# A change to a kernel

A Trainium2 kernel in raw Bass. Each change is traced through the code before it is run; then its result is given, and at the end why.

## The inputs

The reference program's inputs, by name, type and shape:

~~~text
x: float32 [32, 256, 256]
ctx_1024: float32 [32, 256, 256]
itok_Bx1xSx1_0_63: int32 [32, 1, 256, 1]
L0_attn_Wq: float32 [256, 1024]
L0_attn_Wk: float32 [256, 256]
L0_attn_Wv: float32 [256, 256]
L0_attn_Wo: float32 [1024, 256]
L0_xattn_ln_q_w: float32 [256]
L0_xattn_ln_q_b: float32 [256]
L0_xattn_w_q: float32 [256, 256]
L0_xattn_b_q: float32 [256]
L0_xattn_ln_k_w: float32 [256]
L0_xattn_ln_k_b: float32 [256]
L0_xattn_w_k: float32 [256, 256]
L0_xattn_b_k: float32 [256]
L0_xattn_ln_v_w: float32 [256]
L0_xattn_ln_v_b: float32 [256]
L0_xattn_w_v: float32 [256, 256]
L0_xattn_b_v: float32 [256]
L0_xattn_ln_o_w: float32 [256]
L0_xattn_ln_o_b: float32 [256]
L0_xattn_w_o: float32 [256, 256]
L0_xattn_b_o: float32 [256]
L0_ffn_w_gate: float32 [1024, 256]
L0_ffn_w_up: float32 [1024, 256]
L0_ffn_w_down: float32 [256, 1024]
~~~

## The kernel

This version passes the check below. Parts that the changes do not touch are left out, as marked.

~~~python
from contextlib import ExitStack
import numpy as np
import concourse.bass as bass
from concourse import mybir
ALU = mybir.AluOpType
ACT = mybir.ActivationFunctionType
F32 = mybir.dt.float32
BF16 = mybir.dt.bfloat16
F32R = mybir.dt.float32r
I32 = mybir.dt.int32
AX_X = mybir.AxisListType.X
P = 128
B, L, D = 32, 256, 256
TT = L // P
KT = D // P
H, KV, HD = 16, 4, 64
PAIRS = H // 2
XH, XD = 16, 16
WIN = 64
XT = 4
INNER = 1024
IC = INNER // P
MAGIC = 12582912.0
BIG = 1.0e30
EPS = 1e-5
SLOTS = 4
FACTOR = (1.0, 2.0 ** -1, 2.0 ** -4, 2.0 ** -5)
HEAD_ORDER = [8 * (j // 4) + j % 4 + 4 * c for j in range(PAIRS) for c in range(2)]
HALVES = [XD * h + d for h in range(XH) for d in (*range(0, XD, 2), *range(1, XD, 2))]
COUNT = dict(
# ... lines 31 to 43 left out
BANKS = dict(K=3, V=3, Q=3, kT=4, qT=4, O=4, W=4, T=2, TX=3, G=5, U=6, NX=7, QX=7, QXT=7, KV=7, KXT=7, OX=7, BX=7,
             NO=7, PO=7, XQ=7, HT=7, D=7)
SCORES = (0, 1)
XSCORES = (5, 6)
LAST_BANKS = {("KV", 0): 0, ("KV", 1): 1, ("KXT",): 0, ("NX",): 4, ("QX",): 2, ("QXT",): 4, ("OX", 0): 2, ("OX", 1): 2, ("BX", 0): 0, ("BX", 1): 1,
# ... lines 49 to 51 left out
LAST_XSCORES = (0, 1)
RAW = 8
BODY = {
# ... lines 55 to 99 left out
HEAD = {
# ... lines 101 to 177 left out
    "act": [
# ... lines 179 to 191 left out
        (1, 'T', 13), (0, 'SX', 3), (0, 'TX', 3, 0), (1, 'T', 14), (2, 'qT', 1), (0, 'TX', 3, 1), (2, 'S', 0),
        (0, 'OX', 1), (1, 'T', 15), (2, 'S', 1), (2, 'Q', 0, 2), (1, 'O', 3), (2, 'T', 0), (2, 'Q', 1, 2), (0, 'NO'),
        (2, 'T', 1), (2, 'S', 2), (0, 'X2'), (2, 'T', 2), (2, 'V'), (3, 'X'), (2, 'qT', 2), (2, 'T', 3), (2, 'S', 3),
        (1, 'NX'), (2, 'O', 0), (2, 'T', 4), (0, 'G', 0), (2, 'T', 5), (2, 'S', 4), (0, 'G', 1), (2, 'T', 6),
# ... lines 196 to 199 left out
        (1, 'SX', 3), (1, 'TX', 3, 0), (2, 'T', 14), (3, 'qT', 1), (1, 'TX', 3, 1), (3, 'S', 0), (1, 'OX', 1),
        (2, 'T', 15), (3, 'S', 1), (3, 'Q', 0, 2), (0, 'out'), (2, 'O', 3), (3, 'T', 0), (3, 'Q', 1, 2), (1, 'NO'),
        (3, 'T', 1), (3, 'S', 2), (1, 'X2'), (3, 'qT', 2), (3, 'V'), (3, 'T', 2), (4, 'X'), (3, 'T', 3), (3, 'S', 3),
        (2, 'NX'), (3, 'O', 0), (3, 'T', 4), (1, 'G', 0), (3, 'T', 5), (3, 'S', 4), (1, 'G', 1), (3, 'T', 6),
# ... lines 204 to 208 left out
    "pool": [
# ... lines 210 to 218 left out
        (1, 'X1'), (3, 'K'), (1, 'QX'), (3, 'Q', 0, 1), (2, 'R', 8), (2, 'R', 9), (2, 'R', 10), (2, 'R', 11),
        (3, 'Q', 1, 1), (2, 'C'), (0, 'HS', 0), (0, 'HS', 1), (2, 'R', 12), (2, 'R', 13), (2, 'R', 14), (2, 'R', 15),
        (0, 'ZS'), (3, 'R', 0), (2, 'CS'), (3, 'R', 1), (3, 'R', 2), (3, 'Q', 0, 2), (1, 'OS'), (3, 'Q', 1, 2), (1, 'FS'),
        (2, 'YS'), (3, 'R', 3), (3, 'R', 4), (3, 'R', 5), (1, 'QN'), (4, 'X'), (3, 'R', 6), (3, 'R', 7), (2, 'KV', 1),
        (4, 'K'), (2, 'X1'), (2, 'QX'), (3, 'R', 8), (3, 'R', 9), (4, 'Q', 0, 1), (3, 'R', 10), (1, 'HS', 0),
        (4, 'Q', 1, 1), (0, 'prep', 8),
    ],
}
TAIL = {
# ... lines 228 to 232 left out
    "pe": [
        (28, 'HT', 1), (31, 'S', 0), (31, 'qT', 1), (29, 'TX', 3, 0), (28, 'D', 1), (29, 'TX', 3, 1), (30, 'T', 15),
        (31, 'S', 1), (29, 'OX', 1), (31, 'Q', 0, 2), (29, 'BX', 0), (30, 'O', 3), (31, 'T', 0), (29, 'BX', 1),
        (31, 'Q', 1, 2), (29, 'NO'), (31, 'T', 1), (31, 'S', 2), (29, 'PO'), (30, 'W', 1), (30, 'KV', 0), (31, 'qT', 2),
        (31, 'T', 2), (31, 'V'), (30, 'KV', 1), (31, 'T', 3), (31, 'S', 3), (31, 'O', 0), (29, 'XQ'), (31, 'T', 4),
        (30, 'NX'), (31, 'T', 5), (31, 'S', 4), (29, 'G', 0), (29, 'U', 0), (30, 'QX'), (31, 'qT', 3), (29, 'G', 1),
        (29, 'U', 1), (31, 'T', 6), (30, 'KXT'), (29, 'G', 2), (31, 'T', 7), (31, 'S', 5), (29, 'U', 2), (31, 'O', 1),
        (31, 'T', 8), (29, 'G', 3), (29, 'U', 3), (30, 'QXT'), (31, 'T', 9), (31, 'S', 6), (30, 'SX', 0), (31, 'W', 0),
        (31, 'T', 10), (30, 'TX', 0, 0), (30, 'SX', 1), (30, 'TX', 0, 1), (31, 'T', 11), (31, 'S', 7), (30, 'TX', 1, 0),
        (30, 'SX', 2), (31, 'O', 2), (30, 'TX', 1, 1), (29, 'HT', 0), (30, 'SX', 3), (30, 'OX', 0), (30, 'TX', 2, 0),
        (31, 'T', 12), (29, 'D', 0), (30, 'TX', 2, 1), (29, 'HT', 1), (30, 'TX', 3, 0), (29, 'D', 1), (30, 'TX', 3, 1),
        (30, 'OX', 1), (31, 'KV', 0), (31, 'T', 13), (30, 'BX', 0), (31, 'T', 14), (31, 'KV', 1), (30, 'BX', 1),
        (31, 'T', 15), (30, 'NO'), (31, 'O', 3), (30, 'PO'), (31, 'KXT'), (31, 'W', 1), (31, 'fill', 3, 5), (30, 'XQ'),
        (31, 'NX'), (31, 'fill', 3, 6), (30, 'G', 0), (30, 'U', 0), (31, 'QX'), (30, 'G', 1), (31, 'fill', 3, 12),
        (31, 'QXT'), (30, 'U', 1), (31, 'fill', 3, 3), (31, 'SX', 0), (31, 'fill', 2, 12), (31, 'SX', 1), (31, 'TX', 0, 0),
        (31, 'TX', 0, 1), (30, 'G', 2), (30, 'U', 2), (31, 'SX', 2), (31, 'TX', 1, 0), (31, 'TX', 1, 1), (30, 'G', 3),
        (30, 'U', 3), (31, 'SX', 3), (31, 'OX', 0), (31, 'TX', 2, 0), (31, 'TX', 2, 1), (31, 'fill', 7, 4), (31, 'TX', 3, 0),
        (31, 'TX', 3, 1), (31, 'OX', 1), (30, 'HT', 0), (31, 'BX', 0), (31, 'BX', 1), (31, 'fill', 5, 4), (31, 'NO'),
        (30, 'D', 0), (30, 'HT', 1), (31, 'PO'), (30, 'D', 1), (31, 'fill', 5, 42), (31, 'XQ'), (31, 'fill', 3, 2),
        (31, 'G', 0), (31, 'U', 0), (31, 'G', 1), (31, 'U', 1), (31, 'fill', 3, 8), (31, 'G', 2), (31, 'U', 2),
        (31, 'fill', 3, 8), (31, 'G', 3), (31, 'U', 3), (31, 'fill', 3, 16), (31, 'HT', 0), (31, 'fill', 3, 8), (31, 'D', 0),
        (31, 'fill', 3, 8), (31, 'HT', 1), (31, 'fill', 5, 4), (31, 'D', 1),
    ],
    "dve": [
        (29, 'SX', 3), (30, 'CS'), (28, 'D', 0), (30, 'R', 15), (31, 'kT'), (28, 'HT', 1), (31, 'S', 0), (30, 'mask'),
        (28, 'D', 1), (28, 'ZS'), (31, 'qT', 1), (31, 'R', 0), (31, 'R', 1), (31, 'S', 1), (31, 'R', 2), (29, 'BX', 0),
        (31, 'Q', 0, 2), (29, 'BX', 1), (29, 'OS'), (30, 'O', 3), (29, 'NO'), (31, 'S', 2), (31, 'Q', 1, 2), (29, 'PO'),
        (29, 'FS'), (30, 'W', 1), (31, 'R', 3), (31, 'R', 4), (31, 'R', 5), (30, 'KV', 0), (29, 'QN'), (31, 'qT', 2),
        (29, 'QC'), (30, 'KV', 1), (31, 'S', 3), (31, 'R', 6), (29, 'XQ'), (30, 'YS'), (31, 'O', 0), (30, 'NX'),
        (31, 'R', 7), (31, 'S', 4), (29, 'U', 0), (30, 'QX'), (29, 'U', 1), (31, 'qT', 3), (30, 'KXT'), (31, 'R', 8),
        (31, 'R', 9), (29, 'HS', 0), (29, 'U', 2), (31, 'S', 5), (30, 'QXT'), (29, 'U', 3), (31, 'O', 1), (31, 'S', 6),
        (31, 'R', 10), (31, 'R', 11), (31, 'R', 12), (30, 'SX', 0), (31, 'W', 0), (29, 'HS', 1), (30, 'SX', 1), (31, 'S', 7),
        (29, 'HC', 0), (30, 'SX', 2), (29, 'HT', 0), (29, 'HC', 1), (31, 'R', 13), (31, 'R', 14), (31, 'R', 15),
        (30, 'SX', 3), (31, 'CS'), (29, 'D', 0), (29, 'HT', 1), (29, 'D', 1), (29, 'ZS'), (31, 'mask'), (31, 'O', 2),
        (31, 'KV', 0), (30, 'BX', 0), (30, 'BX', 1), (31, 'KV', 1), (30, 'OS'), (30, 'NO'), (31, 'O', 3), (30, 'PO'),
        (30, 'FS'), (31, 'KXT'), (30, 'QN'), (30, 'QC'), (31, 'W', 1), (31, 'YS'), (30, 'XQ'), (31, 'NX'), (30, 'U', 0),
        (31, 'QX'), (31, 'QXT'), (30, 'U', 1), (31, 'SX', 0), (30, 'HS', 0), (31, 'SX', 1), (31, 'TX', 0, 1), (30, 'U', 2),
        (31, 'SX', 2), (31, 'TX', 1, 1), (30, 'U', 3), (31, 'SX', 3), (31, 'TX', 2, 1), (30, 'HC', 0), (30, 'HS', 1),
        (31, 'TX', 3, 1), (30, 'HT', 0), (31, 'BX', 0), (31, 'BX', 1), (31, 'OS'), (30, 'HC', 1), (31, 'NO'), (30, 'D', 0),
        (30, 'HT', 1), (31, 'PO'), (31, 'FS'), (30, 'D', 1), (30, 'ZS'), (31, 'X2'), (31, 'QN'), (31, 'QC'), (31, 'XQ'),
        (31, 'U', 0), (31, 'U', 1), (31, 'HS', 0), (31, 'U', 2), (31, 'U', 3), (31, 'HC', 0), (31, 'HS', 1), (31, 'HT', 0),
        (31, 'HC', 1), (31, 'D', 0), (31, 'HT', 1), (31, 'D', 1), (31, 'ZS'), (31, 'out'),
    ],
    "act": [
        (29, 'TX', 1, 1), (29, 'SX', 2), (29, 'OX', 0), (29, 'TX', 2, 0), (30, 'T', 13), (31, 'kT'), (29, 'TX', 2, 1),
        (29, 'SX', 3), (29, 'TX', 3, 0), (30, 'T', 14), (31, 'qT', 1), (29, 'TX', 3, 1), (31, 'S', 0), (29, 'OX', 1),
        (30, 'T', 15), (31, 'S', 1), (31, 'Q', 0, 2), (30, 'O', 3), (31, 'T', 0), (28, 'out'), (29, 'NO'), (31, 'Q', 1, 2),
        (31, 'T', 1), (31, 'S', 2), (29, 'X2'), (31, 'qT', 2), (31, 'V'), (31, 'T', 2), (31, 'T', 3), (31, 'S', 3),
        (31, 'O', 0), (31, 'T', 4), (30, 'NX'), (29, 'G', 0), (31, 'T', 5), (31, 'S', 4), (29, 'G', 1), (31, 'qT', 3),
        (31, 'T', 6), (31, 'C'), (29, 'G', 2), (31, 'T', 7), (31, 'O', 1), (31, 'T', 8), (29, 'G', 3), (31, 'S', 5),
        (31, 'T', 9), (31, 'S', 6), (30, 'SX', 0), (30, 'TX', 0, 0), (31, 'T', 10), (30, 'TX', 0, 1), (30, 'SX', 1),
        (31, 'T', 11), (30, 'TX', 1, 0), (31, 'S', 7), (30, 'TX', 1, 1), (30, 'SX', 2), (30, 'OX', 0), (30, 'TX', 2, 0),
        (30, 'SX', 3), (30, 'TX', 2, 1), (30, 'TX', 3, 0), (30, 'TX', 3, 1), (31, 'O', 2), (31, 'T', 12), (30, 'OX', 1),
        (31, 'T', 13), (31, 'T', 14), (31, 'T', 15), (30, 'NO'), (31, 'O', 3), (29, 'out'), (30, 'X2'), (31, 'NX'),
        (30, 'G', 0), (30, 'G', 1), (31, 'SX', 0), (31, 'TX', 0, 0), (31, 'SX', 1), (30, 'G', 2), (31, 'TX', 1, 0),
        (31, 'SX', 2), (30, 'G', 3), (31, 'OX', 0), (31, 'TX', 2, 0), (31, 'SX', 3), (31, 'TX', 3, 0), (31, 'OX', 1),
        (31, 'NO'), (30, 'out'), (31, 'G', 0), (31, 'G', 1), (31, 'G', 2), (31, 'G', 3),
    ],
    "pool": [
        (30, 'R', 11), (30, 'R', 12), (28, 'HS', 1), (30, 'R', 13), (30, 'R', 14), (30, 'C'), (30, 'R', 15), (31, 'R', 0),
        (31, 'R', 1), (31, 'R', 2), (28, 'ZS'), (30, 'CS'), (31, 'Q', 0, 2), (29, 'OS'), (31, 'Q', 1, 2), (29, 'FS'),
        (31, 'R', 3), (31, 'R', 4), (31, 'R', 5), (29, 'QN'), (31, 'R', 6), (30, 'YS'), (30, 'KV', 1), (30, 'X1'),
        (31, 'R', 7), (31, 'R', 8), (31, 'R', 9), (30, 'QX'), (31, 'R', 10), (31, 'R', 11), (31, 'C'), (29, 'HS', 0),
        (29, 'HS', 1), (31, 'R', 12), (31, 'R', 13), (31, 'R', 14), (31, 'R', 15), (31, 'CS'), (29, 'ZS'), (30, 'OS'),
        (31, 'KV', 1), (30, 'FS'), (30, 'QN'), (31, 'YS'), (31, 'X1'), (30, 'HS', 0), (30, 'HS', 1), (31, 'OS'), (31, 'FS'),
        (30, 'ZS'), (31, 'HS', 0), (31, 'ZS'),
    ],
}
P_WIDE, P_BIAS, P_CENTRED, P_CROSSED, PRE_DVE = 4, 14, 38, 43, 56
EMPTIED = {
    ("K",): ("rot_prod", 1), ("V",): ("v_ready", 0),
    ("Q", 0, 1): ("rot_prod", 2), ("Q", 1, 1): ("rot_prod", 3), ("Q", 0, 2): ("rot_prod", 4), ("Q", 1, 2): ("rot_prod", 5),
    ("kT",): ("k_ready", 0), ("W", 0): ("y_half", 0), ("W", 1): ("y_ready", 0), ("NX",): ("yT_ready", 0), ("QX",): ("qx_prod", 0), ("QXT",): ("qxT_ready", 0),
    ("load_xT",): ("x_lo", 0), ("load_ctxT",): ("c_lo", 0), ("KXT",): ("kxT_ready", 0), ("NO",): ("noT_ready", 0),
    ("PO",): ("y2_ready", 0), ("XQ",): ("xqT_ready", 0),
}
EMPTIED["prep", 5] = ("w_mean", 0)
EMPTIED.update({("qT", u): ("q_ready", u) for u in range(4)})
EMPTIED.update({("O", u): ("oT_ready", u) for u in range(4)})
EMPTIED.update({("S", p): ("s_neg", 4 * p + 3) for p in range(PAIRS)})
EMPTIED.update({("T", n): ("pT_ready", n) for n in range(H)})
# ... lines 314 to 316 left out
EMPTIED.update({("BX", q): ("o_ready", q) for q in range(TT)})
EMPTIED.update({("G", n): ("gate_ready", n) for n in range(4)})
EMPTIED.update({("U", n): ("h_ready", n) for n in range(4)})
EMPTIED.update({("HT", t): ("hqT_ready", t) for t in range(TT)})
EMPTIED.update({("D", t): ("y3_ready", t) for t in range(TT)})
EMPTIED.update({("KV", t): ("vx_ready", t) for t in range(TT)})
def home(batch, kind, *args):
    return LAST_BANKS.get((kind, *args), BANKS.get(kind)) if batch == B - 1 else BANKS.get(kind)
def xscores(batch):
    return LAST_XSCORES if batch == B - 1 else XSCORES
def holds(batch, kind, args, bank):
    if kind in ("SX", "S"):
        return bank in (xscores(batch) if kind == "SX" else SCORES)
    return bank == (RAW if kind in ("load_xT", "load_ctxT") else home(batch, kind, *args))
FILL = max(x[0] for steps in BODY.values() for x in steps) + 1
def order(engine):
    return HEAD[engine] + [(it - lag, *step) for it in range(FILL, B) for lag, *step in BODY[engine]] + TAIL[engine]
def freed(sem, bank, steps, n):
    for batch, *step in reversed(steps[:n]):
        if holds(batch, step[0], step[1:], bank) or (step == ["prep", 5] and bank == 7):
            if batch == B - 1 and step[0] == "TX":
                _, s, e = step
                return (sem["pTx_last"], s + 1) if e else (sem["pTx_ready"], batch * COUNT["pTx_ready"] + s + 1)
            name, k = EMPTIED[tuple(step)]
            return sem[name], batch * COUNT[name] + k + 1
    return sem["begun"], 1
def build(nc, a, out):
    with ExitStack() as ctx:
        def sb(name, shape, dt=F32):
            return ctx.enter_context(nc.sbuf_tensor(name, shape, dt))
        sem = {name: ctx.enter_context(nc.semaphore(name)) for name in COUNT}
        sem["pTx_last"] = ctx.enter_context(nc.semaphore("pTx_last"))
        sem["begun"] = ctx.enter_context(nc.semaphore("begun"))
        first_loaded = [ctx.enter_context(nc.semaphore(f"first{i}_loaded")) for i in range(3)]
        tables_loaded = [ctx.enter_context(nc.semaphore(f"{n}_loaded")) for n in ("rope", "alibi")]
        gb_loaded = ctx.enter_context(nc.semaphore("gb_loaded"))
        w_split = ctx.enter_context(nc.semaphore("w_split"))
        w_rounded = ctx.enter_context(nc.semaphore("w_rounded"))
        crossed_rounded = ctx.enter_context(nc.semaphore("crossed_rounded"))
        w_sums = ctx.enter_context(nc.semaphore("w_sums"))
        later_loaded = [ctx.enter_context(nc.semaphore(f"{n}_loaded")) for n in ("crossed", "wo", "ternary")]
        pool_consts = ctx.enter_context(nc.semaphore("pool_consts"))
        pre_dve = ctx.enter_context(nc.semaphore("pre_dve"))
        waits_passed = ctx.enter_context(nc.semaphore("waits_passed"))
        pre_pe = ctx.enter_context(nc.semaphore("pre_pe"))
        wo_split = ctx.enter_context(nc.semaphore("wo_split"))
        kx_cleared = ctx.enter_context(nc.semaphore("kx_cleared"))
        psum = [ctx.enter_context(nc.psum_tensor(f"bank{i}", [P, 512], F32)) for i in range(8)]
        def at(name, batch, k=0):
            count = batch * COUNT[name] + k + 1
            return (sem[name], count) if count > 0 else (sem["begun"], 1)
        def landed(name, batch):
            return at(name, batch, COUNT[name] - 1)
        QKV = (2 * KV + H) * HD
        w_hi = sb("w_hi", [P, KT, QKV], F32R)
# ... lines 372 to 417 left out
        qq_lo = sb("qq_lo", [P, 2, 2, L], F32R)
        prob = sb("prob", [P, SLOTS, 2, L])
        nmax = sb("nmax", [P, 2 * H])
        psums = sb("psums", [P, 2 * H])
# ... lines 422 to 453 left out
        x2 = sb("x2", [P, TT, D])
        amx = sb("amx", [P, TT])
        ax = sb("ax", [P, 6, TT])
        xshift = q_sin
        xq = sb("xq", [P, TT, D], BF16)
        xqT = sb("xqT", [P, KT, L], BF16)
        hh = sb("hh", [P, TT, INNER])
        hs = sb("hs", [P, 5, TT])
        hq = sb("hq", [P, INNER], BF16)
        hqT = sb("hqT", [P, IC, P], BF16)
        f_bias = sb("f_bias", [P, TT])
        z_bias = sb("z_bias", [P, TT])
        f_neg = sb("f_neg", [P, TT])
        z_neg = sb("z_neg", [P, TT])
        x2_last = px[:].rearrange("p s h n -> p (s h n)")[:, 0:TT * D].rearrange("p (t n) -> p t n", t=TT)
        y3 = x2
        stage = [pTx[:].rearrange("p h t n -> p (h t n)"), hh[:].rearrange("p t n -> p (t n)"),
                 px[:].rearrange("p s h n -> p (s h n)")]
        raw_w = [hh[:].rearrange("p t n -> p (t n)")[:, 0:QKV], px[:].rearrange("p s h n -> p (s h n)")[:, 0:QKV]]
        spare = [t[:].rearrange(p) for t, p in ((hh, "p t n -> p (t n)"), (px, "p s h n -> p (s h n)"))]
        bwide = spare[0][:, 0:1024].rearrange("p (c k n) -> p c k n", c=4, k=KT)
        qk_bias = spare[0][:, 1024:1536].rearrange("p (c n) -> p c n", c=2)
        tok_bias = [spare[1][:, i * 512:(i + 1) * 512].rearrange("p (t n) -> p t n", t=TT) for i in range(2)]
        sin_bias = [spare[1][:, i * 512:(i + 1) * 512].rearrange("p (t n) -> p t n", t=TT) for i in range(2, 4)]
        raw_kvx = stage[0][:, 0:1024].rearrange("p (k n) -> p k n", k=KT)
        raw_qx = stage[0][:, 1024:1536].rearrange("p (k n) -> p k n", k=KT)
        raw_ox = stage[0][:, 1536:2048].rearrange("p (k n) -> p k n", k=KT)
        raw_wo = kx[:].rearrange("p k h n -> p (k h n)").rearrange("p (k n) -> p k n", k=PAIRS)
        tables = [[(rope[:].rearrange("p c t n -> p (c t n)"), a["rope"]), (q_scale[:], a["q_scale"])],
                  [(alibi[:].rearrange("p m n -> p (m n)"), a["alibi"])]]
        later_loads = [[
# ... lines 485 to 499 left out
        x_dram = a["x"].rearrange("(b t p) d -> b p t d", t=TT, p=P)
        ctx_dram = a["ctx"].rearrange("(b t p) d -> b p t d", t=TT, p=P)
        cell_cols = a["cell"].rearrange("(b t p) -> b p t", t=TT, p=P)
        cell_rows = a["cell"].rearrange("(b t) -> b t", t=L)
        out_dram = out.rearrange("(b t p) d -> b p t d", t=TT, p=P)
        POOL_CONSTS = 8
        block = ctx.enter_context(nc.Block())
        @block.sync
        def _(sp):
            def one(ap, b):
                return ap[bass.ds(b, 1)]
            def run(steps):
                for place, (b, *step) in enumerate(steps):
                    kind, args = step[0], step[1:]
                    if kind == "first":
                        i, = args
# ... lines 516 to 522 left out
                    elif kind == "loads":
# ... lines 524 to 528 left out
                        for i, (dst, src) in enumerate(later_loads[g]):
                            if g == 0 and i == 5:
                                sp.wait_ge(w_split, 3 * KT)
                            sp.dma_start(dst, src).then_inc(later_loaded[g], 16)
# ... lines 533 to 567 left out
                    elif kind == "store":
                        sp.wait_ge(*at("out_ready", b))
                        sp.dma_start(one(out_dram, b).rearrange("a p t d -> (a p) t d"), (x2_last if b == B - 1 else y3[:])).then_inc(sem["stored"], 16)
            run(order("sp"))
            sp.wait_ge(*landed("stored", B - 1))
        @block.tensor
        def _(pe):
            mm = nc.tensor.matmul
            def transposes(bank, blocks):
                for n, src in enumerate(blocks):
                    last = nc.tensor.transpose(bank[:, n * P:(n + 1) * P], src, ident[:])
                return last
            def transposes16(bank, blocks):
                for n, src in enumerate(blocks):
                    last = nc.tensor.transpose(bank[:].bitcast(BF16)[:, n * P:(n + 1) * P], src, ident16[:])
                return last
            def project(n, t, to, cols):
                parts = ((x_hi, w_hi), (x_lo, w_hi), (x_hi, w_lo))
                for i in range(KT * 3):
                    k, (xs, ws) = i // 3, parts[i % 3]
                    last = mm(to, xs[:, k, t * P:(t + 1) * P], ws[:, k, cols], start=i == 0, stop=i == KT * 3 - 1)
                return last
            def by_token(bank, xs, ws):
                parts = ((xs[0], ws[0]), (xs[1], ws[0]), (xs[0], ws[1]))
                for t in range(TT):
                    for i in range(KT * 3):
                        k, (x, w) = i // 3, parts[i % 3]
                        last = mm(bank[:, t * D:(t + 1) * D], x[:, k, t * P:(t + 1) * P], w[:, k, :], start=i == 0, stop=i == KT * 3 - 1)
                return last
# ... lines 597 to 623 left out
            def run(steps):
                for place, (b, *step) in enumerate(steps):
# ... lines 626 to 662 left out
                    elif kind == "qT":
                        u, = args
                        pe.wait_ge(*at("rot_sum", b, 2 if u < 2 else 4))
                        pe.wait_ge(*freed(sem, bank, steps, place))
                        transposes(psum[bank], [qtok[:, t, (2 * (u % 2) + m) * P:(2 * (u % 2) + m + 1) * P]
# ... lines 668 to 815 left out
                    elif kind == "U":
# ... lines 817 to 821 left out
                        for k in range(KT):
                            last = mm(psum[bank][:], xqT[:, k, t * P:(t + 1) * P], wu16[:, k, c * 512:(c + 1) * 512],
                                      start=k == 0, stop=k == KT - 1)
                        last.then_inc(sem["U_mm"], 1)
                    elif kind == "HT":
                        t, = args
# ... lines 828 to 840 left out
        def _(dve):
            v = nc.vector
            def prepare(n):
# ... lines 844 to 858 left out
                elif n == 2:
                    for m in range(2):
                        for t in range(TT):
                            rows = qk_bias[:, m, :].rearrange("p (h d) -> p h d", h=XH)
                            dst = tok_bias[m][:, t, :].rearrange("p (h d) -> p h d", h=XH)
                            sines = sin_bias[m][:, t, :].rearrange("p (h d) -> p h d", h=XH)
                            v.tensor_tensor(dst, rows, ropex[:, m, 0, t:t + 1, :].to_broadcast([P, XH, XD]), ALU.mult).then_inc(pre_dve, 1)
                            for i in range(2):
                                v.tensor_tensor(sines[:, :, i * 8:(i + 1) * 8], rows[:, :, (1 - i) * 8:(2 - i) * 8],
# ... lines 868 to 900 left out
            def ternary(m):
                done = P_CROSSED + 4 + 3 * m
                v.tensor_scalar(stage[m], stage[m], wrec[:, m:m + 1], MAGIC, ALU.mult, ALU.add).then_inc(pre_dve, 1)
                dve.wait_ge(pre_dve, done + 1)
                v.tensor_scalar(stage[m], stage[m], MAGIC, 1.0, ALU.subtract, ALU.min).then_inc(pre_dve, 1)
                dve.wait_ge(pre_dve, done + 2)
                v.tensor_scalar((wg16, wu16, wd16)[m][:].rearrange("p k n -> p (k n)"), stage[m], -1.0, None, ALU.max).then_inc(pre_dve, 1)
                dve.wait_ge(pre_dve, done + 3)
            def run(steps):
                for place, (b, *step) in enumerate(steps):
# ... lines 911 to 1126 left out
                    elif kind == "QN":
                        dve.wait_ge(*at("x2_ready", b))
                        v.tensor_reduce(amx[:], x2_last if b == B - 1 else x2[:], AX_X, ALU.max, apply_absolute_value=True).then_inc(sem["quant_x"], 1)
                        dve.wait_ge(*at("quant_x", b, 0))
                        for t in range(TT):
# ... lines 1132 to 1155 left out
                    elif kind == "QC":
                        dve.wait_ge(*at("xq_shift", b))
                        dve.wait_ge(*at("XQ_mm", b - 1))
                        v.tensor_scalar(xq[:], xshift[:], MAGIC, 127.0, ALU.subtract, ALU.min).then_inc(sem["xq_ready"], 1)
                    elif kind == "XQ":
                        dve.wait_ge(*at("XQ_mm", b))
                        v.tensor_scalar(xqT[:], bank[:].bitcast(BF16)[:, 0:KT * L].rearrange("p (k n) -> p k n", k=KT),
                                        -128.0, None, ALU.max).then_inc(sem["xqT_ready"], 1)
                    elif kind == "U":
                        n, = args
                        t, c = n // 2, n % 2
                        part = hh[:, t, c * 512:(c + 1) * 512]
                        dve.wait_ge(*at("tanh_ready", b, n))
                        v.scalar_tensor_tensor(out=part, in0=part, scalar=1.0, in1=psum[home(b, "G", n)][:], op0=ALU.add, op1=ALU.mult)\
                            .then_inc(sem["gate_ready"], 1)
                        dve.wait_ge(*at("gate_ready", b, n))
                        dve.wait_ge(*at("U_mm", b, n))
                        v.tensor_tensor(part, part, bank[:], ALU.mult).then_inc(sem["h_ready"], 1)
                    elif kind == "HS":
                        t, = args
                        dve.wait_ge(*at("h_ready", b, 2 * t + 1))
                        v.tensor_reduce(hs[:, 0, t:t + 1], hh[:, t, :], AX_X, ALU.max, apply_absolute_value=True).then_inc(sem["quant_h"], 1)
                        dve.wait_ge(*at("quant_h", b, 4 * t))
                        v.tensor_scalar(hs[:, 1, t:t + 1], hs[:, 0, t:t + 1], ax[:, 5, t:t + 1], EPS, ALU.mult, ALU.max).then_inc(sem["quant_h"], 1)
                        dve.wait_ge(*at("quant_h", b, 4 * t + 1))
                        v.reciprocal(hs[:, 2, t:t + 1], hs[:, 1, t:t + 1]).then_inc(sem["quant_h"], 1)
                        v.tensor_scalar(hs[:, 4, t:t + 1], hs[:, 1, t:t + 1], 1.0 / 127.0, wk1[:, 2:3], ALU.mult, ALU.mult).then_inc(sem["quant_h"], 1)
                        dve.wait_ge(*at("quant_h", b, 4 * t + 2))
                        v.tensor_scalar(hs[:, 3, t:t + 1], hs[:, 2, t:t + 1], 127.0, ax[:, 5, t:t + 1], ALU.mult, ALU.mult).then_inc(sem["hs_ready"], 1)
                        if b == B - 1 and t == 1:
                            dve.wait_ge(*at("hs_ready", b, t))
                            v.tensor_scalar(hh[:, t, :], hh[:, t, :], hs[:, 3, t:t + 1], MAGIC, ALU.mult, ALU.add).then_inc(sem["hq_shift"], 1)
                    elif kind == "HC":
                        t, = args
                        dve.wait_ge(*at("hq_shift", b, t))
                        dve.wait_ge(*at("HT_mm", b, t - 1))
                        v.tensor_scalar(hq[:], hh[:, t, :], MAGIC, 127.0, ALU.subtract, ALU.min).then_inc(sem["hq_ready"], 1)
                    elif kind == "HT":
                        t, = args
                        dve.wait_ge(*at("HT_mm", b, t))
                        v.tensor_scalar(hqT[:], bank[:].bitcast(BF16).rearrange("p (k n) -> p k n", k=IC),
                                        -128.0, None, ALU.max).then_inc(sem["hqT_ready"], 1)
                    elif kind == "D":
                        t, = args
                        dve.wait_ge(*at("D_mm", b, t))
                        rows = (x2_last if b == B - 1 else x2)[:, t, :]
                        v.scalar_tensor_tensor(out=rows, in0=bank[:, 0:D], scalar=hs[:, 4, t:t + 1], in1=rows,
                                               op0=ALU.mult, op1=ALU.add).then_inc(sem["y3_ready"], 1)
                    elif kind == "ZS":
                        dve.wait_ge(*at("y3_ready", b, 1))
                        for t in range(TT):
                            v.bn_stats(z_bn[:, t, :], (x2_last if b == B - 1 else y3)[:, t, :]).then_inc(sem["z_st"], 1)
                        dve.wait_ge(*at("z_st", b, 1))
                        dve.sem_inc(waits_passed, 1)
# ... lines 1210 to 1214 left out
        def _(act):
            def run(steps):
                for place, (b, *step) in enumerate(steps):
                    kind, args = step[0], step[1:]
                    bank = psum[home(b, kind, *args) or 0]
                    if kind == "first":
                        i, = args
                        cols = slice(512 * i, 512 * i + 512)
                        act.wait_ge(first_loaded[i], 16 * KT)
                        for k in range(KT):
                            nc.scalar.copy(w_hi[:, k, cols], raw_w[k][:, cols]).then_inc(w_rounded, 1)
                    elif kind == "wo_split":
                        act.wait_ge(later_loaded[1], 16)
                        nc.scalar.copy(wo_hi[:], raw_wo).then_inc(wo_split, 1)
                    elif kind == "tables":
                        if args[0] == 0:
                            act.wait_ge(tables_loaded[0], 16 * len(tables[0]))
                    elif kind == "prep":
                        if args[0] == 4:
                            act.wait_ge(pre_dve, P_CENTRED)
                            for hi, rawer in ((wkvx_hi, raw_kvx), (wqx_hi, raw_qx), (wox_hi, raw_ox)):
                                nc.scalar.copy(hi[:], rawer).then_inc(crossed_rounded, 1)
                        elif args[0] == 5:
                            act.wait_ge(later_loaded[2], 16 * len(later_loads[2]))
# ... lines 1239 to 1246 left out
                    elif kind == "X":
                        act.wait_ge(*landed("xT_loaded", b))
                        act.wait_ge(*at("proj_mm", b - 1, 4))
                        act.wait_ge(*at("V_mm", b - 1))
                        nc.scalar.copy(x_hi[:], xT[:]).then_inc(sem["x_hi"], 1)
                    elif kind == "C":
                        act.wait_ge(*landed("ctxT_loaded", b))
                        act.wait_ge(*at("KV_mm", b - 1, 1))
                        nc.scalar.copy(c_hi[:], cT[:]).then_inc(sem["c_hi"], 1)
                    elif kind == "X2":
                        act.wait_ge(*landed("stored", b - 1))
# ... lines 1258 to 1266 left out
                    elif kind == "Q":
                        t, c = args
                        n = 2 * c + t - 1
                        act.wait_ge(*at("proj_mm", b, n))
                        nc.scalar.copy(qtok[:, t, :], bank[:]).then_inc(sem["q_raw"], 1)
                    elif kind == "V":
                        act.wait_ge(*at("O_mm", b - 1, 3))
                        act.wait_ge(*at("V_mm", b))
                        nc.scalar.copy(v_sb[:], bank[:].rearrange("p (t n) -> p t n", t=TT)).then_inc(sem["v_ready"], 1)
                    elif kind == "kT":
                        act.wait_ge(*at("kT_mm", b))
                        nc.scalar.copy(kk_hi[:], bank[:].rearrange("p (h n) -> p h n", h=2)).then_inc(sem["k_hi"], 1)
                    elif kind == "qT":
                        u, = args
# ... lines 1281 to 1283 left out
                    elif kind == "S":
                        p, = args
                        for q in range(2):
                            for c in range(2):
                                i = 4 * p + 2 * q + c
                                act.wait_ge(*at("s_neg", b, i))
                                nc.scalar.activation(prob[:, (2 * p + q) % SLOTS, c, :], prob[:, (2 * p + q) % SLOTS, c, :], ACT.Exp,
                                                     bias=nmax[:, i:i + 1], scale=-1.0, accum_out=psums[:, i:i + 1])\
                                    .then_inc(sem["p_exp"], 1)
                    elif kind == "T":
                        n, = args
                        p, q = n // 2, n % 2
                        act.wait_ge(*at("T_mm", b, n))
                        nc.scalar.copy(pT[:, p % 2, :, :, q * P:(q + 1) * P].rearrange("p c k n -> p (c k) n"),
                                       bank[:].rearrange("p (c n) -> p c n", c=4)).then_inc(sem["pT_ready"], 1)
                    elif kind == "O":
                        u, = args
                        act.wait_ge(*at("O_mm", b, u))
                        half = slice(2 * (u % 2), 2 * (u % 2) + 2)
                        nc.scalar.copy(oT_hi[:, half, :], bank[:].rearrange("p (m n) -> p m n", m=2)).then_inc(sem["oT_hi"], 1)
                    elif kind == "NX":
                        act.wait_ge(*at("NX_mm", b))
                        nc.scalar.copy(yT_hi[:], bank[:].rearrange("p (k n) -> p k n", k=KT)).then_inc(sem["yT_hi"], 1)
                    elif kind == "NO":
                        act.wait_ge(*at("NO_mm", b))
                        nc.scalar.copy(noT_hi[:], bank[:].rearrange("p (k n) -> p k n", k=KT)).then_inc(sem["noT_hi"], 1)
                    elif kind == "SX":
                        s, = args
                        for i in range(8):
                            act.wait_ge(*at("sx_neg", b, 8 * s + i))
                            ins = nc.scalar.activation(px[:, s % 2, i, :], px[:, s % 2, i, :], ACT.Exp,
                                                       bias=nmx[:, 8 * s + i:8 * s + i + 1], scale=-1.0)
                            if i % 4 == 3:
                                ins.then_inc(sem["px_exp"], 1)
                    elif kind == "TX":
                        s, e = args
                        act.wait_ge(*at("TX_mm", b, 2 * s + e))
                        nc.scalar.copy(pTx[:, 4 * e:4 * e + 4, s % 2, :], bank[:].rearrange("p (h n) -> p h n", h=4))\
                            .then_inc(sem["pTx_ready"], 1)
                    elif kind == "OX":
                        g, = args
                        act.wait_ge(*at("OX_mm", b, g))
                        nc.scalar.copy(ox[:, 2 * g:2 * g + 2, :], bank[:].rearrange("p (t n) -> p t n", t=2)).then_inc(sem["ox_ready"], 1)
                    elif kind == "G":
                        n, = args
                        t, c = n // 2, n % 2
                        if n == 0:
                            act.wait_ge(*at("xs_tanh", b))
                        if c == 0:
                            act.wait_ge(*at("hq_ready", b - 1, t))
                        act.wait_ge(*at("G_mm", b, n))
                        nc.scalar.activation(hh[:, t, c * 512:(c + 1) * 512], bank[:], ACT.Tanh, scale=ax[:, 4, t:t + 1])\
                            .then_inc(sem["tanh_ready"], 1)
            act.wait_ge(pool_consts, 4)
            nc.scalar.activation(psums[:, 0:1], minus_half[:, 0:1], ACT.Exp)
            run(order("act"))
        @block.gpsimd
        def _(pool):
            g = nc.gpsimd
            def run(steps):
                for place, (b, *step) in enumerate(steps):
                    kind, args = step[0], step[1:]
                    if kind == "kx_clear":
                        pool.wait_ge(w_sums, 3)
# ... lines 1348 to 1373 left out
                    elif kind == "R":
                        n, = args
                        pool.wait_ge(*at("p_recip", b, n))
                        g.tensor_tensor(prob[:, n % SLOTS, :, :], prob[:, n % SLOTS, :, :],
                                        precs[:, 2 * n:2 * n + 2].unsqueeze(2).to_broadcast([P, 2, L]), ALU.mult)\
                            .then_inc(sem["p_norm"], 1)
# ... lines 1380 to 1396 left out
                    elif kind == "QX":
                        pool.wait_ge(*at("qx_prod", b))
                        g.tensor_tensor(qx_tok[:], qx_tok[:], q_sin[:], ALU.add).then_inc(sem["qx_rot"], 1)
                    elif kind == "KV" and args[0] == 1:
                        pool.wait_ge(*at("kx_prod", b, 1))
                        g.tensor_tensor(kx_tok[:], kx_tok[:], k_sin[:], ALU.add).then_inc(sem["kx_rot"], 1)
# ... lines 1403 to 1418 left out
                        if b < B - 1:
                            g.tensor_scalar(f_neg[:], f_mv[:, :, 0], -1.0, None, ALU.mult).then_inc(sem["f_neg"], 1)
                        pool.wait_ge(*at("f_eps", b))
                        g.tensor_tensor(f_rstd[:, 0:TT], f_var[:, 0:TT], minus_half[:, 0:TT], ALU.pow).then_inc(sem["f_rstd"], 1)
                        if b < B - 1:
                            pool.wait_ge(*at("f_neg", b))
                            pool.wait_ge(*at("f_rstd", b))
                            g.tensor_tensor(f_bias[:], f_neg[:], f_rstd[:, 0:TT], ALU.mult).then_inc(sem["f_bias"], 1)
                    elif kind == "QN":
                        pool.wait_ge(*at("xq_ready", b - 1))
                        pool.wait_ge(*at("xs_ready", b))
                        pool.sem_inc(waits_passed, 1)
                        for t in range(TT):
                            ins = g.tensor_scalar(xshift[:, t, :], x2[:, t, :], ax[:, 2, t:t + 1], MAGIC, ALU.mult, ALU.add)
                        ins.then_inc(sem["xq_shift"], 1)
                    elif kind == "HS":
                        t, = args
                        pool.wait_ge(*at("hs_ready", b, t))
                        pool.sem_inc(waits_passed, 1)
                        g.tensor_scalar(hh[:, t, :], hh[:, t, :], hs[:, 3, t:t + 1], MAGIC, ALU.mult, ALU.add).then_inc(sem["hq_shift"], 1)
                    elif kind == "ZS":
                        pool.wait_ge(*at("z_mv", b, 1))
                        pool.sem_inc(waits_passed, 1)
                        g.tensor_scalar(z_var[:, 0:TT], z_mv[:, :, 1], EPS, None, ALU.add).then_inc(sem["z_eps"], 1)
                        if b < B - 1:
                            g.tensor_scalar(z_neg[:], z_mv[:, :, 0], -1.0, None, ALU.mult).then_inc(sem["z_neg"], 1)
                        pool.wait_ge(*at("z_eps", b))
                        g.tensor_tensor(z_rstd[:, 0:TT], z_var[:, 0:TT], minus_half[:, 0:TT], ALU.pow).then_inc(sem["z_rstd"], 1)
                        if b < B - 1:
                            pool.wait_ge(*at("z_neg", b))
                            pool.wait_ge(*at("z_rstd", b))
# ... lines 1450 to 1462 left out
def rope_table(n, dim, first):
    inv = (np.float32(1.0) / np.power(np.float32(10000.0), np.arange(0, dim, 2, dtype=np.float32) / np.float32(dim))).astype(np.float32)
    freqs = (np.arange(first, first + n, dtype=np.float32)[:, None] * inv[None, :]).astype(np.float32)
    emb = np.concatenate([freqs, freqs], axis=-1).astype(np.float64)
    return np.cos(emb), np.sin(emb)
def by_tile(table):
    return table.reshape(TT, P, -1).transpose(1, 0, 2).reshape(P, -1)
def constants():
    f = lambda x: np.ascontiguousarray(x, dtype=np.float32)
# ... lines 1472 to 1482 left out
    second = k > WIN + q % WIN
    return dict(rope=f(rope), alibi=f(alibi), q_scale=f(q_scale), ropex=f(np.concatenate(ropex, axis=1)), pen=f(np.concatenate([first, second], axis=1)))
def kernel(**inputs):
    import concourse.bacc as bacc
# ... lines 1487 to 1492 left out
    arrays = dict(
        x=x, xT=x.T, ctx=context, ctxT=context.T, cell=t["itok_Bx1xSx1_0_63"].reshape(B * L),
        wqkv=np.concatenate([t["L0_attn_Wk"], t["L0_attn_Wv"], t["L0_attn_Wq"].reshape(D, H, HD)[:, HEAD_ORDER].reshape(D, H * HD)], axis=1),
        wo=t["L0_attn_Wo"].reshape(H, HD, D)[HEAD_ORDER].reshape(H * HD, D),
# ... lines 1497 to 1504 left out
    aps = {k: nc.dram_tensor(f"in_{k}", v.shape, mybir.dt.from_np(v.dtype), kind="ExternalInput").ap() for k, v in arrays.items()}
    out = nc.dram_tensor("out_y", (B * L, D), F32, kind="ExternalOutput").ap()
    build(nc, aps, out)
    r = launch(nc, [{f"in_{k}": v for k, v in arrays.items()}], core_ids=[0])
    return r.results[0]["out_y"].reshape(B, L, D)
~~~

## The check

Each version is built for the chip and then run in the instruction-level simulator with its race detector on. The run must end, and the outputs must be finite and agree with the reference within bounds. A version can fail by a data race, a semaphore race, a deadlock, NaN or inf, wrong values, a read of memory that it has not written, or a refusal by the build. The simulator fills memory that was never written with NaN and refuses most reads of bytes that still belong to an earlier tile.

## Change 1, to the kernel above

~~~diff
--- before.py
+++ after.py
@@ -270,7 +270,7 @@
         (31, 'SX', 2), (31, 'TX', 1, 1), (30, 'U', 3), (31, 'SX', 3), (31, 'TX', 2, 1), (30, 'HC', 0), (30, 'HS', 1),
         (31, 'TX', 3, 1), (30, 'HT', 0), (31, 'BX', 0), (31, 'BX', 1), (31, 'OS'), (30, 'HC', 1), (31, 'NO'), (30, 'D', 0),
         (30, 'HT', 1), (31, 'PO'), (31, 'FS'), (30, 'D', 1), (30, 'ZS'), (31, 'X2'), (31, 'QN'), (31, 'QC'), (31, 'XQ'),
-        (31, 'U', 0), (31, 'U', 1), (31, 'HS', 0), (31, 'U', 2), (31, 'U', 3), (31, 'HC', 0), (31, 'HS', 1), (31, 'HT', 0),
+        (31, 'U', 0), (31, 'U', 1), (31, 'U', 2), (31, 'HS', 0), (31, 'U', 3), (31, 'HC', 0), (31, 'HS', 1), (31, 'HT', 0),
         (31, 'HC', 1), (31, 'D', 0), (31, 'HT', 1), (31, 'D', 1), (31, 'ZS'), (31, 'out'),
     ],
     "act": [
@@ -286,7 +286,7 @@
         (31, 'T', 13), (31, 'T', 14), (31, 'T', 15), (30, 'NO'), (31, 'O', 3), (29, 'out'), (30, 'X2'), (31, 'NX'),
         (30, 'G', 0), (30, 'G', 1), (31, 'SX', 0), (31, 'TX', 0, 0), (31, 'SX', 1), (30, 'G', 2), (31, 'TX', 1, 0),
         (31, 'SX', 2), (30, 'G', 3), (31, 'OX', 0), (31, 'TX', 2, 0), (31, 'SX', 3), (31, 'TX', 3, 0), (31, 'OX', 1),
-        (31, 'NO'), (30, 'out'), (31, 'G', 0), (31, 'G', 1), (31, 'G', 2), (31, 'G', 3),
+        (31, 'NO'), (30, 'out'), (31, 'G', 0), (31, 'U', 0), (31, 'G', 1), (31, 'U', 1), (31, 'G', 2), (31, 'G', 3),
     ],
     "pool": [
         (30, 'R', 11), (30, 'R', 12), (28, 'HS', 1), (30, 'R', 13), (30, 'R', 14), (30, 'C'), (30, 'R', 15), (31, 'R', 0),
@@ -295,7 +295,7 @@
         (31, 'R', 7), (31, 'R', 8), (31, 'R', 9), (30, 'QX'), (31, 'R', 10), (31, 'R', 11), (31, 'C'), (29, 'HS', 0),
         (29, 'HS', 1), (31, 'R', 12), (31, 'R', 13), (31, 'R', 14), (31, 'R', 15), (31, 'CS'), (29, 'ZS'), (30, 'OS'),
         (31, 'KV', 1), (30, 'FS'), (30, 'QN'), (31, 'YS'), (31, 'X1'), (30, 'HS', 0), (30, 'HS', 1), (31, 'OS'), (31, 'FS'),
-        (30, 'ZS'), (31, 'HS', 0), (31, 'ZS'),
+        (30, 'ZS'), (31, 'U', 0), (31, 'U', 1), (31, 'HS', 0), (31, 'ZS'),
     ],
 }
 P_WIDE, P_BIAS, P_CENTRED, P_CROSSED, PRE_DVE = 4, 14, 38, 43, 56
@@ -337,6 +337,8 @@
             if batch == B - 1 and step[0] == "TX":
                 _, s, e = step
                 return (sem["pTx_last"], s + 1) if e else (sem["pTx_ready"], batch * COUNT["pTx_ready"] + s + 1)
+            if batch == B - 1 and step[0] == "U":
+                return sem["up_copied"], step[1] + 1
             name, k = EMPTIED[tuple(step)]
             return sem[name], batch * COUNT[name] + k + 1
     return sem["begun"], 1
@@ -346,6 +348,8 @@
             return ctx.enter_context(nc.sbuf_tensor(name, shape, dt))
         sem = {name: ctx.enter_context(nc.semaphore(name)) for name in COUNT}
         sem["pTx_last"] = ctx.enter_context(nc.semaphore("pTx_last"))
+        sem["up_copied"] = ctx.enter_context(nc.semaphore("up_copied"))
+        sem["up_done"] = ctx.enter_context(nc.semaphore("up_done"))
         sem["begun"] = ctx.enter_context(nc.semaphore("begun"))
         first_loaded = [ctx.enter_context(nc.semaphore(f"first{i}_loaded")) for i in range(3)]
         tables_loaded = [ctx.enter_context(nc.semaphore(f"{n}_loaded")) for n in ("rope", "alibi")]
@@ -466,6 +470,7 @@
         f_neg = sb("f_neg", [P, TT])
         z_neg = sb("z_neg", [P, TT])
         x2_last = px[:].rearrange("p s h n -> p (s h n)")[:, 0:TT * D].rearrange("p (t n) -> p t n", t=TT)
+        up_last = prob[:].rearrange("p s c n -> p (s c n)")[:, 0:1024].rearrange("p (h n) -> p h n", h=2)
         y3 = x2
         stage = [pTx[:].rearrange("p h t n -> p (h t n)"), hh[:].rearrange("p t n -> p (t n)"),
                  px[:].rearrange("p s h n -> p (s h n)")]
@@ -1168,12 +1173,18 @@
                         dve.wait_ge(*at("tanh_ready", b, n))
                         v.scalar_tensor_tensor(out=part, in0=part, scalar=1.0, in1=psum[home(b, "G", n)][:], op0=ALU.add, op1=ALU.mult)\
                             .then_inc(sem["gate_ready"], 1)
-                        dve.wait_ge(*at("gate_ready", b, n))
-                        dve.wait_ge(*at("U_mm", b, n))
-                        v.tensor_tensor(part, part, bank[:], ALU.mult).then_inc(sem["h_ready"], 1)
+                        if b < B - 1 or t == 1:
+                            dve.wait_ge(*at("gate_ready", b, n))
+                            dve.wait_ge(*at("U_mm", b, n))
+                            v.tensor_tensor(part, part, bank[:], ALU.mult).then_inc(sem["h_ready"], 1)
                     elif kind == "HS":
                         t, = args
-                        dve.wait_ge(*at("h_ready", b, 2 * t + 1))
+                        if b < B - 1:
+                            dve.wait_ge(*at("h_ready", b, 2 * t + 1))
+                        elif t == 0:
+                            dve.wait_ge(sem["up_done"], 2)
+                        else:
+                            dve.wait_ge(*at("h_ready", b, 1))
                         v.tensor_reduce(hs[:, 0, t:t + 1], hh[:, t, :], AX_X, ALU.max, apply_absolute_value=True).then_inc(sem["quant_h"], 1)
                         dve.wait_ge(*at("quant_h", b, 4 * t))
                         v.tensor_scalar(hs[:, 1, t:t + 1], hs[:, 0, t:t + 1], ax[:, 5, t:t + 1], EPS, ALU.mult, ALU.max).then_inc(sem["quant_h"], 1)
@@ -1324,6 +1335,10 @@
                         g, = args
                         act.wait_ge(*at("OX_mm", b, g))
                         nc.scalar.copy(ox[:, 2 * g:2 * g + 2, :], bank[:].rearrange("p (t n) -> p t n", t=2)).then_inc(sem["ox_ready"], 1)
+                    elif kind == "U":
+                        n, = args
+                        act.wait_ge(*at("U_mm", b, n))
+                        nc.scalar.copy(up_last[:, n, :], bank[:]).then_inc(sem["up_copied"], 1)
                     elif kind == "G":
                         n, = args
                         t, c = n // 2, n % 2
@@ -1431,6 +1446,12 @@
                         for t in range(TT):
                             ins = g.tensor_scalar(xshift[:, t, :], x2[:, t, :], ax[:, 2, t:t + 1], MAGIC, ALU.mult, ALU.add)
                         ins.then_inc(sem["xq_shift"], 1)
+                    elif kind == "U":
+                        n, = args
+                        rows = hh[:, 0, n * 512:(n + 1) * 512]
+                        pool.wait_ge(*at("gate_ready", b, n))
+                        pool.wait_ge(sem["up_copied"], n + 1)
+                        g.tensor_tensor(rows, rows, up_last[:, n, :], ALU.mult).then_inc(sem["up_done"], 1)
                     elif kind == "HS":
                         t, = args
                         pool.wait_ge(*at("hs_ready", b, t))
~~~

### Trace

1. The hunks in order:
 - DVE tail: `(31, 'U', 2)` moves ahead of `(31, 'HS', 0)`.
 - Act tail: `(31, 'U', 0)` goes after `G 0`, and `(31, 'U', 1)` after `G 1`.
 - Pool tail: `(31, 'U', 0)` and `(31, 'U', 1)` go before `(31, 'HS', 0)`.
 - `freed`: a batch 31 `U` returns `up_copied, step[1] + 1`.
 - Two new semaphores, `up_copied` and `up_done`.
 - `up_last`, a view of `prob`, 1024 fp32 columns as [P, 2, 512].
 - DVE `U`: in batch 31 the second product stays only for t == 1.
 - DVE `HS`: new waits in batch 31.
 - Act `U`: copies a PSUM bank to `up_last`.
 - Pool `U`: multiplies `hh[:, 0, half]` by `up_last`.

2. Does the shifted `h_ready` count still match its waits? `U 0..3` each gave one increment per batch, so batch 30 ends at 31*4 = 124 if `COUNT["h_ready"]` is 4; that dict is left out, but `EMPTIED` and the four `U` steps agree with 4. In batch 31 only n = 2 and n = 3 increment: 125 and 126. `HS 1` waits `at("h_ready", 31, 1)` = 126, which is both halves of `hh[:, 1]`. `HS 0` waits `up_done` 2 instead. Printed waits on 127 or 128 would come only from `freed` for `U 2` and `U 3`, and that path is redirected.

3. Does `HS 0` see a complete row? Pool n = 0 waits `gate_ready` 125 and `up_copied` 1, then writes columns 0..511. Pool n = 1 waits `gate_ready` 126 and `up_copied` 2, then writes 512..1023. Each increments `up_done` on the engine instruction itself. The Trainium skill, on GPSIMD, says that completion with a write means the data has landed in SBUF from all eight cores. Value 2 therefore covers both halves, and the `tensor_reduce` of `hh[:, 0, :]` reads finished products.

4. DVE loses two waits for n = 0 and 1: its own `gate_ready` wait and `U_mm`. After `U 0`'s gate product the next DVE instruction is `U 1`'s, on other columns and another G step. Then `U 2` works in `hh[:, 1, 0:512]`, waiting `tanh_ready` for 2, its own `gate_ready` 127 and `U_mm` for 2. Neither neighbour reads the bytes of the gate products just issued; the reader is pool, behind `gate_ready`. Both `gate_ready` increments come from one strict-FIFO queue, so 125 is met by n = 0.

5. Is `prob` dead when act writes it? `prob` is [P, 4, 2, 256], 512 columns a slot, so `up_last[:, 0]` is slot 0 and `up_last[:, 1]` is slot 1. Steps use slot n % 4, so the last users are steps 12 and 13 of batch 31. Act runs `(31, 'T', 12)` and `(31, 'T', 13)` earlier in its tail, and each begins with `act.wait_ge(*at("T_mm", b, n))`. Those waits follow PE's reads of the slots as the step names and `T_mm` imply; the PE `T` body is left out. Pool's `R 12` and `R 13` write the slots and increment `p_norm`, which feeds the transposes. Pool's own `R 15` touches slot 3. The exponentials of `S` are act's own earlier work, and their slots pass through the same `T` waits. No printed step writes slots 0 or 1 afterwards. Whether `fill` reads `prob` is in a left-out line.

6. Do the bytes of `up_last` exist before pool reads? Act copies n, increments `up_copied` to n + 1, and pool waits n + 1. Shapes are [P, 512] against `bank[:]` of 512 fp32, and `rows` of 512 columns. Act may read PSUM; pool touches only SBUF, so the ban on GPSIMD with PSUM is respected. All three pool operands are fp32. `bank` in act comes from `home(31, 'U', n)`, the bank PE uses. The view adds no SBUF.

7. Does pool's later `HS 0` race with its own `U`? It waits `hs_ready`, which follows DVE's reduce, which follows `up_done` 2. Across Q7 cores the partitions are the same ones as well, so the rewrite of `hh[:, 0, :]` comes after both products.

8. Can act and DVE collide on `hh`? `G 1` writes `hh[:, 0, 512:]` while pool may be on `hh[:, 0, 0:512]`: disjoint. `G 2` and `G 3` write row 1. DVE's gate for half 1 waits `tanh_ready` before touching it.

9. Can the new queue order form a cycle? PE runs `G 0, U 0, G 1, U 1, fill, G 2, U 2, fill, G 3, U 3`. Act runs `G 0, U 0, G 1, U 1, G 2, G 3`: each copy needs a matmul that stands before the next G on PE. DVE's `U 2` needs act's `G 2`, which follows act's `U 1`; that needs only `U_mm`. `HS 0` on DVE needs pool, whose preceding `(30, 'ZS')` needs `z_mv` from DVE's `(30, 'ZS')`, much earlier. Moving `U 2` before `HS 0` removes nothing that `U 2` depends on. No cycle arises on these lines.

10. Bank release. For n = 0 and 1, act's copy is now the reader of the U bank, and `up_copied` 1 and 2 say it is done. The G banks are still released by `gate_ready`. For n = 2 and 3 the function would return 3 and 4, but act increments `up_copied` only twice. Would any PE step ask? It would if a later PE step's bank had `U 2` or `U 3` as its last holder. With the default `U=6` for all four, `U 3` would find `U 2` and wait on `up_copied` 3 for ever.

11. Whether the default holds depends on `LAST_BANKS`, whose lines 49 to 51 are left out. The printed entries move every late step named there off its default, and keys of the form `("OX", 0)`, `("BX", 1)` show per-index placement. `LAST_XSCORES` shows a tail spread over banks. Steps `TX`, `NO`, `PO`, `XQ`, `G`, `U`, `HT` and `D` remain for three left-out lines, room for indexed entries of `U`. If `U 2` and `U 3` have banks not taken again by `U 3`, `HT` or `D`, the values 3 and 4 are never requested. The printed lines do not settle this, and no deadlock can be derived from them.

12. Could an early `up_copied` release let PE overwrite a bank someone still reads? DVE no longer reads the banks of `U 0` and `U 1`; act alone does, and the increment sits on the copy. PSUM collisions by bank and quadrant between act and a later PE write are ordered by that wait.

13. Weighing. The arithmetic is unchanged up to product grouping: gate times up, in fp32, merely on another engine. Data and semaphore order close on the printed lines. The riskiest new access is act's write into slots 0 and 1 of `prob`, closed by `act.wait_ge(*at("T_mm", b, n))` for n = 12 and 13. The one open danger is a hang through `return sem["up_copied"], step[1] + 1` for n = 2 or 3, resting on unseen bank assignments. The forecast is a pass, with deadlock as the main alternative.

Verdict before the run: it passes the check (chance of passing: 66 in 100).

### Result

The version passed the check.

## Why change 1 passed

A near version failed with a semaphore race:

~~~text
SemaphoreRace: DVE (I-33123) increments semaphore 202:h_ready from 126 to 127 and is not ordered after PE (I-22702)'s wait for it >= 126, which can be met by Pool (I-44489) (incremented it to 126) and also by this update: on hardware the wait may pass after either.
~~~

From that version to this one:

~~~diff
--- before.py
+++ after.py
@@ -338,4 +338,6 @@
                 _, s, e = step
                 return (sem["pTx_last"], s + 1) if e else (sem["pTx_ready"], batch * COUNT["pTx_ready"] + s + 1)
+            if batch == B - 1 and step[0] == "U":
+                return sem["up_copied"], step[1] + 1
             name, k = EMPTIED[tuple(step)]
             return sem[name], batch * COUNT[name] + k + 1
@@ -347,5 +349,6 @@
         sem = {name: ctx.enter_context(nc.semaphore(name)) for name in COUNT}
         sem["pTx_last"] = ctx.enter_context(nc.semaphore("pTx_last"))
-        up_copied = ctx.enter_context(nc.semaphore("up_copied"))
+        sem["up_copied"] = ctx.enter_context(nc.semaphore("up_copied"))
+        sem["up_done"] = ctx.enter_context(nc.semaphore("up_done"))
         sem["begun"] = ctx.enter_context(nc.semaphore("begun"))
         first_loaded = [ctx.enter_context(nc.semaphore(f"first{i}_loaded")) for i in range(3)]
@@ -1177,5 +1180,10 @@
                     elif kind == "HS":
                         t, = args
-                        dve.wait_ge(*at("h_ready", b, 2 * t + 1))
+                        if b < B - 1:
+                            dve.wait_ge(*at("h_ready", b, 2 * t + 1))
+                        elif t == 0:
+                            dve.wait_ge(sem["up_done"], 2)
+                        else:
+                            dve.wait_ge(*at("h_ready", b, 1))
                         v.tensor_reduce(hs[:, 0, t:t + 1], hh[:, t, :], AX_X, ALU.max, apply_absolute_value=True).then_inc(sem["quant_h"], 1)
                         dve.wait_ge(*at("quant_h", b, 4 * t))
@@ -1331,5 +1339,5 @@
                         n, = args
                         act.wait_ge(*at("U_mm", b, n))
-                        nc.scalar.copy(up_last[:, n, :], bank[:]).then_inc(up_copied, 1)
+                        nc.scalar.copy(up_last[:, n, :], bank[:]).then_inc(sem["up_copied"], 1)
                     elif kind == "G":
                         n, = args
@@ -1443,6 +1451,6 @@
                         rows = hh[:, 0, n * 512:(n + 1) * 512]
                         pool.wait_ge(*at("gate_ready", b, n))
-                        pool.wait_ge(up_copied, n + 1)
-                        g.tensor_tensor(rows, rows, up_last[:, n, :], ALU.mult).then_inc(sem["h_ready"], 1)
+                        pool.wait_ge(sem["up_copied"], n + 1)
+                        g.tensor_tensor(rows, rows, up_last[:, n, :], ALU.mult).then_inc(sem["up_done"], 1)
                     elif kind == "HS":
                         t, = args
~~~

Batch 31 splits the products of `U` over Pool and DVE, so a counter that both raise can break. The run shows the rule: a wait must not be reachable by an increment it does not count that nothing orders after the wait or after the increments it counts. The message reports a breach of that rule.

In the near version Pool ended its products with `.then_inc(sem["h_ready"], 1)`, while DVE still raised `h_ready` for `U 2` and `U 3`. From 31*4 = 124, Pool's two make 126. DVE's `U 2` could make the second of those counts while Pool's other half was open. The message names PE's wait for 126, met by Pool and also by DVE's update. The wait is likely the one `freed` returned for `("U", 1)`: 31*4 + 1 + 1 = 126.

Now each counter has one raising engine in batch 31: act raises `up_copied`, Pool `up_done`, DVE `h_ready` (125 and 126). `return sem["up_copied"], step[1] + 1` gives PE 2, which only act's copy of `U 1` can supply. `dve.wait_ge(sem["up_done"], 2)` likewise guards `HS 0`; the near version's `at("h_ready", b, 2 * t + 1)`, also 126, had that opening too, though the message does not name it.

On a chip. No chip run of this version is shown, and a pass in the simulator leaves that open.

The trace in hindsight. The forecast was right. Steps 2, 3 and 10 carried it: the shifted counts 125 and 126, `up_done` at 2, and the PE release moved to `up_copied`. The trace never asked whether two engines could raise one counter, the fault of the near version, so the reason for separate semaphores went unsaid.

Step 11's condition is incomplete: `G 3` also runs on PE after `U 2`, so it too must not take the bank of `U 2`.

Step 11 rested on left-out lines of `LAST_BANKS`. The pass settles that doubt: no PE step waited for `up_copied` 3 or 4, as act raises it twice and the run ended. Step 5 leaned on the unseen PE bodies of `T` and `fill`; the race detector found no conflict on `prob` in the simulator.

To carry over. When part of a step's work moves to another engine, check, for every wait on each semaphore it raised, that any increment the wait does not count is ordered after the wait or after the increments it counts, including waits returned indirectly by a bank-release helper such as `freed`.
